# A change to a kernel

A Trainium2 kernel in Tile. Each change is traced through the code before it is run; then its result is given, and at the end why.

## The inputs

The reference program's inputs, by name, type and shape:

~~~text
x: float32 [8, 64, 64, 192]
L0_conv_W_in: float32 [768, 192]
L0_conv_conv_w: float32 [384, 1, 3, 3]
L0_conv_conv_b: float32 [384]
L0_conv_x_proj_weight: float32 [2, 70, 384]
L0_conv_A_logs: float32 [12]
L0_conv_Ds: float32 [12]
L0_conv_dt_bias: float32 [12]
L0_conv_init_states: float32 [12, 64, 32]
L0_conv_W_out: float32 [192, 384]
L0_conv_W1: float32 [768, 192]
L0_conv_b1: float32 [768]
L0_conv_W2: float32 [192, 768]
L0_conv_b2: float32 [192]
L1_conv_bn1_g: float32 [96]
L1_conv_bn1_b: float32 [96]
L1_conv_bn1_m: float32 [96]
L1_conv_bn1_v: float32 [96]
L1_conv_bn2_g: float32 [96]
L1_conv_bn2_b: float32 [96]
L1_conv_bn2_m: float32 [96]
L1_conv_bn2_v: float32 [96]
L1_conv_bn3_g: float32 [96]
L1_conv_bn3_b: float32 [96]
L1_conv_bn3_m: float32 [96]
L1_conv_bn3_v: float32 [96]
L1_conv_conv1_w: float32 [3, 3, 96, 96]
L1_conv_conv1_b: float32 [96]
L1_conv_conv2_w: float32 [3, 3, 96, 96]
L1_conv_conv2_b: float32 [96]
L1_conv_conv3_w: float32 [1, 1, 96, 96]
L1_conv_conv3_b: float32 [96]
L1_conv_ln_g: float32 [96]
L1_conv_ln_b: float32 [96]
L1_conv_in_proj_w: float32 [384, 96]
L1_conv_conv2d_w: float32 [3, 3, 1, 192]
L1_conv_conv2d_b: float32 [192]
L1_conv_x_proj_w: float32 [4, 38, 192]
L1_conv_dt_proj_w: float32 [4, 192, 6]
L1_conv_dt_proj_b: float32 [4, 192]
L1_conv_A_logs: float32 [4, 192, 16]
L1_conv_Ds: float32 [4, 192]
L1_conv_out_norm_g: float32 [192]
L1_conv_out_norm_b: float32 [192]
L1_conv_out_proj_w: float32 [96, 192]
~~~

## The kernel

This version passes the check below. Parts that the changes do not touch are left out, as marked.

~~~python
from contextlib import ExitStack
import concourse.bass as bass
import concourse.tile as tile
from concourse import mybir
from concourse.bass import ds
from concourse.masks import make_identity, make_upper_triangular
from concourse._compat import with_exitstack
F32 = mybir.dt.float32
BF16 = mybir.dt.bfloat16
AF = mybir.ActivationFunctionType
ALU = mybir.AluOpType
PSUM = bass.MemoryType.PSUM
DRAM = bass.MemoryType.DRAM
HH = WW = 64
L = HH * WW
# ... lines 16 to 24 left out
S = 64
Q = 2 * S
NC = L // Q
GC = 8
# ... lines 29 to 31 left out
LC = 1024
# ... lines 33 to 51 left out
class Shared:
    def __init__(self, tc):
        self.tc, self.nc, self.pin = tc, tc.nc, tc.keep_in_program_order
# ... lines 55 to 57 left out
    def one(self, name):
# ... lines 59 to 66 left out
    def pool(self, name, bufs=1):
        return self.tc.tile_pool(name=name, bufs=bufs, side="right")
    def exp_again(self):
        self.pin(self.nc.scalar.preload_act_table_set("natural_log_exp_and_others"))
def setup(cx, cp, dp, p0, p1):
# ... lines 72 to 82 left out
    after = cp.tile([128, 128], F32, tag="after", name="after")
# ... lines 84 to 107 left out
    nc.scalar.activation(k["neg_a0"], k["neg_a0"], AF.Exp)
# ... lines 109 to 140 left out
    nc.scalar.activation(k["neg_a"], k["neg_a"], AF.Exp)
# ... lines 142 to 158 left out
    for n, v in (("eps", 1e-5), ("one", 1.0), ("minus", -1.0)):
        k[n] = cp.tile([128, 1], F32, tag=n, name=n)
        nc.gpsimd.memset(k[n], v)
    for i, bias in (("1", None), ("2", "conv1_b"), ("3", "conv2_b")):
        g, b, m, v = (const(p1[f"bn{i}_{n}"].unsqueeze(1), [CH, 1], f"bn{i}_{n}") for n in "gbmv")
        nc.scalar.activation(v, v, AF.Sqrt, bias=k["eps"][:CH])
        nc.vector.reciprocal(v, v)
        nc.vector.tensor_mul(g, g, v)
        if bias is None:
            nc.vector.tensor_scalar_mul(m, m, -1.0)
        else:
            cb = const(p1[bias].unsqueeze(1), [CH, 1], bias)
# ... lines 171 to 176 left out
    for n, c0, c1 in (("xa", 0, 128), ("xb", 128, DI), ("za", DI, DI + 128), ("zb", DI + 128, 2 * DI)):
        ps = cx.one("ps_b")
# ... lines 179 to 218 left out
def among(gen, calls):
    calls = list(calls)
    for n, cost in enumerate(gen):
# ... lines 222 to 244 left out
def depthwise(cx, pss, diags, pad):
    nc, pin = cx.nc, cx.pin
    for t, (dy, dx) in enumerate(TAPS):
        for i, (ps, diag) in enumerate(zip(pss, diags)):
# ... lines 249 to 258 left out
    cx.pin(cx.nc.sync.dma_start(out=tiles[0], in_=src[0:128]))
    yield None
    for i in range(2):
        cx.pin(cx.nc.sync.dma_start(out=tiles[1][64 * i : 64 * (i + 1)], in_=src[128:C]))
    yield None
def product(cx, outs, weight, cols, xa, xbs):
    nc, pin = cx.nc, cx.pin
    for out, x in zip(outs, xa):
        pin(nc.tensor.matmul(out, lhsT=weight[0][:, cols], rhs=x, start=True, stop=False))
    for b, (out, x) in enumerate(zip(outs, xbs)):
        pin(nc.tensor.matmul(out, lhsT=weight[1][64 * b : 64 * (b + 1), cols], rhs=x, start=False, stop=True))
def conv0(cx, x):
    nc, pin, k = cx.nc, cx.pin, cx.k
    NP, R2 = NB // 2, 2 * RB
    with cx.pool("cw0") as wp, cx.pool("v0", 2) as vp:
        first = [wp.tile([n, WW], F32, tag=f"first{n}", name=f"first{n}") for n in (128, 64)]
        pin(nc.sync.dma_start(out=first[0], in_=x[0:128, 0:WW]))
        pin(nc.sync.dma_start(out=first[1], in_=x[128:C, 0:WW]))
# ... lines 277 to 279 left out
        def load(p):
# ... lines 281 to 285 left out
            for b, n in enumerate((na, nb)):
# ... lines 287 to 294 left out
        def project(p, j):
            pad = pads[j]
            cols = slice(j * 128, (j + 1) * 128)
            if p == 0:
                ps = cx.one("ps_in")
# ... lines 300 to 306 left out
            pss = [cx.one("ps_in") for b in range(2)]
            xa, xb = xts[p]
            product(
                cx, [ps[:, : n * WW] for ps, n in zip(pss, ns)], w_in, cols,
                [xa[:, b * RB * WW : (b * RB + n) * WW] for b, n in enumerate(ns)],
                [xb[64 * b : 64 * (b + 1), : n * WW] for b, n in enumerate(ns)],
            )
            yield 1.8
            for b, n in enumerate(ns):
                rows_in(j, pss[b], n, 2 + b * RB)
            yield 1.8
        def convolve(p, j):
            pss = [cx.one("ps_cv") for i in range(2)]
            yield from depthwise(cx, pss, [diag[0:64, j], diag[64:128, j]], pads[j])
            for i, ps in enumerate(pss):
                xc = xcs[p, 2 * j + i] = vp.tile([128, 512], F32, tag="xc", name="xc", bufs=7)
                pin(nc.scalar.activation(xc, ps, AF.Silu, bias=k["cb"][:, 2 * j + i : 2 * j + i + 1]))
            cx.exp_again()
        def turn(p, q):
            here = slice(q * 128, (q + 1) * 128)
            xo = vp.tile([128, 2, INNER0], F32, tag="xo", name="xo", bufs=3)
            po = vp.tile([128, 2, 2 * NP0], F32, tag="po", name="po")
            for g in range(2):
                ps = cx.one("ps_x")
                for i in range(3):
                    pin(nc.tensor.transpose(ps[:, i * 128 : (i + 1) * 128], xcs[p, 3 * g + i][:, here], k["ident"]))
                pin(nc.scalar.copy(
                    xo[:, :, g * 192 : (g + 1) * 192].rearrange("t b (i c) -> t b i c", i=3),
                    ps[:, : 3 * 128].rearrange("t (i b c) -> t b i c", b=2, c=64),
                ))
                yield 0.6
            pss = [cx.one("ps_p") for b in range(2)]
            for i in range(2 * NJ):
                for b in range(2):
                    side = slice(64 * b, 64 * (b + 1))
                    pin(nc.tensor.matmul(
                        pss[b][:, : 2 * NP0], lhsT=xcs[p, i][side, here], rhs=xp[side, i, :],
                        start=i == 0, stop=i == 2 * NJ - 1,
                    ))
                if i % 3 == 2:
                    yield 1.4
            for b in range(2):
                pin(nc.scalar.copy(po[:, b, :], pss[b][:, : 2 * NP0]))
            yield None
            for rows, t in ((k["xrows"], xo), (k["prows"].rearrange("l k m -> l (k m)"), po)):
                at = p * R2 * WW
                dst = rows[at : at + R2 * WW].rearrange("(b q t) c -> q t b c", b=2, t=128)[q]
                pin(nc.sync.dma_start(out=dst, in_=t))
        w_in = tile_split(wp, "w_in", INNER0)
        yield from load_split(cx, w_in, k["p0_w_in"][:, :INNER0])
        load(0)
        yield None
        pads = [wp.tile([128, R2 + 2, PW], F32, tag=f"pad{j}", name=f"pad{j}") for j in range(NJ)]
        diag = wp.tile([128, NJ, 9, 64], F32, tag="diag", name="diag")
        for j in range(NJ):
            pin(nc.sync.dma_start(out=diag[:, j], in_=k["diag0"][:, j]))
            yield None
        xp = wp.tile([128, 2 * NJ, 2 * NP0], F32, tag="xp0", name="xp0")
        for i in range(2):
            pin(nc.sync.dma_start(
                out=xp[64 * i : 64 * (i + 1)], in_=k["p0_xp"].rearrange("(j p) k m -> p j (k m)", p=64)
            ))
        yield from pause(2)
        for j in range(NJ):
            pin(nc.gpsimd.memset(pads[j], 0.0))
        yield from pause(2)
        load(1)
        yield from pause(2)
        load(1)
        for j in range(NJ):
            yield from project(0, j)
        for p in range(NP):
            for j in range(NJ):
                yield from convolve(p, j)
                if p + 1 < NP and j > 0:
                    yield from project(p + 1, j - 1)
            if p + 1 < NP:
                yield from project(p + 1, NJ - 1)
                if p + 2 < NP:
                    load(p + 2)
            for q in range(4):
                yield from turn(p, q)
def ssd(cx):
    nc, pin, k = cx.nc, cx.pin, cx.k
    K2 = 2 * NH
    chunks = [slice(i * S, (i + 1) * S) for i in range(2)]
    states_of = [slice(d * N0, (d + 1) * N0) for d in range(2)]
    def flat(ap):
        return ap.rearrange("p h c -> p (h c)")
    with cx.pool("g0", 2) as gp, cx.pool("s0", 2) as sp:
        H = sp.tile([2 * N0, NH, HP], F32, tag="H", name="H", bufs=4)
        pin(nc.sync.dma_start(out=H, in_=k["p0_h0"].rearrange("n (h p) -> n h p", p=HP)))
        state = {0: H}
        groups, st = {}, {}
        def group(g):
            both = gp.tile([128, GC, 2, 2, N0], F32, tag="both", name="both")
            raw = gp.tile([128, GC, 2, NH], F32, tag="raw", name="raw")
            for d in range(2):
                for i, (at, dims) in enumerate(token_rows(k["prows"], d, g * GC, GC)):
                    def rows(col, n):
                        return bass.AP(k["prows"].tensor, k["prows"].offset + at + d * NP0 + col, dims + [[1, n]])
                    for bc in range(2):
                        pin(nc.sync.dma_start(out=both[chunks[i], :, bc, d, :], in_=rows(bc * N0, N0)))
                    pin(nc.sync.dma_start(out=raw[chunks[i], :, d, :], in_=rows(2 * N0, NH)))
            yield
            dt, ta, tb, tc, da = (
                gp.tile([128, GC * K2], F32, tag=n, name=n, bufs=2 if n[0] == "d" else 1)
                for n in ("dt", "ta", "tb", "tc", "da")
            )
            by_chunk = "p (c k) -> p c k"
            pin(nc.gpsimd.tensor_add(
                dt.rearrange("p (c d h) -> p c d h", d=2, h=NH), raw,
                bcast(k["dtb0"].rearrange("p (d h) -> p d h", d=2), 1, GC),
            ))
            yield
            pin(nc.scalar.activation(ta, dt, AF.Abs))
            pin(nc.scalar.activation(ta, ta, AF.Exp, scale=-1.0))
            pin(nc.scalar.activation(tb, ta, AF.Identity, bias=k["one"]))
            pin(nc.scalar.activation(tc, tb, AF.Ln))
            pin(nc.scalar.activation(tb, tb, AF.Identity, bias=k["minus"]))
            pin(nc.scalar.activation(dt, dt, AF.Relu))
            yield
            pin(nc.gpsimd.tensor_sub(tb, tb, ta))
            pin(nc.gpsimd.tensor_sub(tc, tc, tb))
            pin(nc.gpsimd.tensor_add(dt, dt, tc))
            pin(nc.gpsimd.tensor_mul(
                da.rearrange(by_chunk, k=K2), dt.rearrange(by_chunk, k=K2), bcast(k["neg_a0"], 1, GC)
            ))
            yield
            upto = gp.tile([128, GC * K2], F32, tag="upto", name="upto")
            toend = gp.tile([128, GC * K2], F32, tag="toend", name="toend")
            for out, w in ((upto, k["tri"]), (toend, k["after"])):
                ps = cx.one("ps_u")
                pin(nc.tensor.matmul(ps[:, : GC * K2], lhsT=w, rhs=da, start=True, stop=True))
                pin(nc.scalar.activation(out, ps[:, : GC * K2], AF.Exp))
            over = gp.tile([2 * N0, 2, GC, NH], F32, tag="over", name="over")
            ps = cx.one("ps_o")
            for i in range(2):
                for d in range(2):
                    pin(nc.tensor.matmul(
                        ps[states_of[d], i * GC * NH : (i + 1) * GC * NH], lhsT=k["ones"][:, i, :],
                        rhs=da.rearrange(by_chunk, k=K2)[:, :, d * NH : (d + 1) * NH], start=True, stop=True,
                    ))
            pin(nc.scalar.activation(over.rearrange("p i c h -> p (i c h)"), ps[: 2 * N0, : 2 * GC * NH], AF.Exp))
            yield
            pin(nc.gpsimd.tensor_mul(toend, toend, dt))
            groups[g] = both, over, *(t.rearrange(by_chunk, k=K2) for t in (dt, da, upto, toend))
        coming = group(0)
        for n in (8, 2, 2, 3, 2):
            next(coming)
            yield from pause(n)
        next(coming, None)
        coming = None
        def fetch(c):
            nonlocal coming
            if c % GC == 1 and c // GC + 1 < NC // GC:
                coming = group(c // GC + 1)
            if coming is not None:
                next(coming, None)
            da = groups[c // GC][3]
            R = sp.tile([128, K2, S], F32, tag="R", name="R", bufs=1)
            pin(nc.gpsimd.tensor_mul(R, bcast(k["upto"], 1, K2), bcast(da[:, c % GC, :], 2, S)))
            st[c] = {"R": R}
            yield 0.0
        def decays(c):
            both = groups[c // GC][0]
            X = sp.tile([128, 2, NH, HP], F32, tag="X", name="X")
            pin(nc.sync.dma_start(out=flat(X[:, 0]), in_=k["xrows"][c * Q : (c + 1) * Q]))
            for i, (at, dims) in enumerate(token_rows(k["xrows"], 1, c, 1)):
                src = bass.AP(k["xrows"].tensor, k["xrows"].offset + at, [dims[0], [1, INNER0]])
                pin(nc.sync.dma_start(out=flat(X[chunks[i], 1]), in_=src))
            ps = cx.one("ps_t")
            for i in range(2):
                pin(nc.tensor.transpose(
                    ps[: 2 * N0, i * Q : (i + 1) * Q], both[:, c % GC, i].rearrange("p d n -> p (d n)"), k["ident"]
                ))
            yield 0.6
            bc = sp.tile([2 * N0, 2, Q], F32, tag="bc", name="bc")
            pin(nc.scalar.copy(bc.rearrange("p i t -> p (i t)"), ps[: 2 * N0, : 2 * Q]))
            M = sp.tile([128, 2, NH, S], F32, tag="M", name="M")
            R = st[c].pop("R")
            for d in range(2):
                ps = cx.one("ps_d")[:, : NH * S]
                pin(nc.tensor.matmul(ps, lhsT=k["after"], rhs=flat(R[:, d * NH : (d + 1) * NH, :]), start=True, stop=False))
                pin(nc.tensor.matmul(ps, lhsT=k["ident16"], rhs=flat(k["hide"]), start=False, stop=True))
                if d == 1:
                    pin(nc.scalar.activation(flat(M[:, 0]), ahead, AF.Exp))
                yield 1.0
                ahead = ps
            pin(nc.scalar.activation(flat(M[:, 1]), ahead, AF.Exp))
            st[c].update(X=X, bc=bc, M=M)
        def weigh(c):
            _, over, dt, _, _, toend = groups[c // GC]
            X, bc, M = (st[c][v] for v in ("X", "bc", "M"))
            pss = [cx.one("ps_g")[:, :S] for d in range(2)]
            for i, here in enumerate(chunks):
                for d, nd in enumerate(states_of):
                    pin(nc.tensor.matmul(pss[d][here], lhsT=bc[nd, 0, here], rhs=bc[nd, 1, here], start=True, stop=True))
            heads = "p d h c -> p (d h) c"
            Hm = sp.tile([2 * N0, NH, HP], F32, tag="H", name="Hm", bufs=4)
            pin(nc.gpsimd.tensor_mul(Hm, state[c], bcast(over[:, 0, c % GC, :], 2, HP)))
            xw = sp.tile([128, 2, NH, HP], F32, tag="xw", name="xw", bufs=1)
            pin(nc.gpsimd.tensor_mul(xw.rearrange(heads), X.rearrange(heads), bcast(toend[:, c % GC, :], 2, HP)))
            yield 0.4
            yield None
            for d in range(2):
                pin(nc.vector.tensor_mul(M[:, d], M[:, d], bcast(pss[d], 1, NH)))
            dtx = sp.tile([128, 2, NH, HP], F32, tag="dtx", name="dtx", bufs=1)
            pin(nc.gpsimd.tensor_mul(dtx.rearrange(heads), X.rearrange(heads), bcast(dt[:, c % GC, :], 2, HP)))
            st[c].update(dtx=dtx, xw=xw, Hm=Hm)
        def outputs(c):
            both, over, _, _, upto, _ = groups[c // GC]
            X, bc, M, xw, dtx, Hm = (st[c].pop(v) for v in ("X", "bc", "M", "xw", "dtx", "Hm"))
            pss = [cx.one("ps_s")[: 2 * N0, :INNER0] for i in range(2)]
            for i, here in enumerate(chunks):
                for d, nd in enumerate(states_of):
                    pin(nc.tensor.matmul(
                        pss[i][nd], lhsT=both[here, c % GC, 0, d, :], rhs=flat(xw[here, d]), start=True, stop=True
# ... lines 525 to 527 left out
            ps = pss[0].rearrange("p (h c) -> p h c", c=HP)
            pin(nc.vector.tensor_add(Hm, ps, Hm))
            Hn = sp.tile([2 * N0, NH, HP], F32, tag="H", name="Hn", bufs=4)
            pin(nc.gpsimd.tensor_mul(Hn, Hm, bcast(over[:, 1, c % GC, :], 2, HP)))
# ... lines 532 to 535 left out
            psh = [cx.one("ps_h")[:, :INNER0] for d in range(2)]
            for i, here in enumerate(chunks):
                for d, nd in enumerate(states_of):
                    pin(nc.tensor.matmul(
                        psh[d][here], lhsT=bc[nd, 1, here], rhs=flat((H, Hm)[i][nd]), start=True, stop=True
# ... lines 541 to 543 left out
            ps = pss[1].rearrange("p (h c) -> p h c", c=HP)
            pin(nc.vector.tensor_add(Hn, ps, Hn))
            yo = sp.tile([128, 2, NH, HP], F32, tag="yo", name="yo")
            for d in range(2):
                ps = psh[d].rearrange("p (h c) -> p h c", c=HP)
                pin(nc.vector.tensor_mul(yo[:, d], ps, bcast(upto[:, c % GC, d * NH : (d + 1) * NH], 2, HP)))
            psy = [cx.one("ps_y")[:, :INNER0] for d in range(2)]
            for d in range(2):
                for h in range(NH):
                    for here in chunks:
                        pin(nc.tensor.matmul(
                            psy[d][here, h * HP : (h + 1) * HP], lhsT=M[here, d, h, :], rhs=dtx[here, d, h, :],
                            start=True, stop=d == 1,
                        ))
                    if d == 0:
                        for here in chunks:
                            pin(nc.tensor.matmul(
                                psy[d][here, h * HP : (h + 1) * HP], lhsT=k["skip0"][here, h, :], rhs=X[here, d, h, :],
# ... lines 562 to 568 left out
        def store(c):
# ... lines 570 to 573 left out
            for i, (at, dims) in enumerate(token_rows(y[1], 1, c, 1)):
# ... lines 575 to 578 left out
def mlp0(cx, x, x1):
    nc, pin, k = cx.nc, cx.pin, cx.k
# ... lines 581 to 584 left out
    with cx.pool("mw0") as wp, cx.pool("m0", 2) as mp:
        gT = wp.tile([128, 2, NJ, T], F32, tag="gT", name="gT")
        h1 = wp.tile([128, NF, 2, T], F32, tag="h1", name="h1")
        tiles = (slice(0, 2), slice(2, 3))
        xs, ys, os = {}, {}, {}
        def both(a, b):
            return [a[:, here] for here in blocks], [b[low] for low in lows]
        def loads(i):
            xs[i] = mp.tile([128, 2 * T], F32, tag="xa", name="xa"), mp.tile([128, T], F32, tag="xb", name="xb")
            ys[i] = [[], []]
            def load_x():
                a, b = xs[i]
                pin(nc.sync.dma_start(out=a, in_=x[0:128, i * 2 * T : (i + 1) * 2 * T]))
                for v, low in enumerate(lows):
                    pin(nc.sync.dma_start(out=b[low], in_=x[128:C, (2 * i + v) * T : (2 * i + v + 1) * T]))
            def load_y(v, d):
                t = mp.tile([128, 2, INNER0], F32, tag=f"y{d}", name=f"y{d}", bufs=4 - 2 * d)
# ... lines 602 to 608 left out
        def gate(i):
            for js in tiles:
                pss = [cx.one("ps_z") for b in range(2)]
                n = js.stop - js.start
                for j in range(n):
                    at = slice(j * T, (j + 1) * T)
                    cols = slice((js.start + j) * 128, (js.start + j + 1) * 128)
                    product(cx, [ps[:, at] for ps in pss], w_z, cols, *both(*xs[i]))
                    if j + 1 < n:
                        yield 1.8
                for b, ps in enumerate(pss):
# ... lines 620 to 623 left out
            cx.exp_again()
        def turn(i):
            for b, (y, _) in enumerate(ys.pop(i)):
                pss = []
                for js in tiles:
                    ps = cx.one("ps_t")
# ... lines 630 to 633 left out
                    pss.append(ps)
                yield 1.2
                yield None
                for js, ps in zip(tiles, pss):
                    g = gT[:, b, js, :].rearrange("p j t -> p (j t)")
                    pin(nc.vector.tensor_mul(g, ps[:, : (js.stop - js.start) * T], g))
        def narrow(weight, n, rhs, psa, psb):
# ... lines 641 to 643 left out
            for f in range(n):
                for b, low in enumerate(lows):
# ... lines 646 to 649 left out
        def project(i):
# ... lines 651 to 653 left out
            psa, psb = (cx.one("ps_o") for v in range(2))
# ... lines 655 to 659 left out
        def expand(i):
            for f in range(0, NF, 2):
                pss = [cx.one("ps_h") for b in range(2)]
                for n in range(2):
                    at = slice(n * T, (n + 1) * T)
                    cols = slice((f + n) * 128, (f + n + 1) * 128)
                    product(cx, [ps[:, at] for ps in pss], w1, cols, *both(*os[i]))
                    if n == 0:
                        yield 1.8
                for n in range(2):
                    for b, ps in enumerate(pss):
                        pin(nc.scalar.activation(
                            h1[:, f + n, b, :], ps[:, n * T : (n + 1) * T], AF.Silu, bias=k["b1"][:, f + n : f + n + 1]
                        ))
                if f == NF - 2:
                    cx.exp_again()
                yield 1.8
        def contract(i):
            oa, ob = os.pop(i)
            psa, psb = (cx.one("ps_m") for v in range(2))
# ... lines 680 to 686 left out
            for v, low in enumerate(lows):
                pin(nc.sync.dma_start(out=x1[128:C, (2 * i + v) * T : (2 * i + v + 1) * T], in_=ob[low]))
        w_z, w1 = (tile_split(wp, n, m) for n, m in (("w_z", INNER0), ("w1", HID)))
        w_out = wp.tile([128, NJ, C], F32, tag="w_out", name="w_out")
        w2 = wp.tile([128, NF, C], F32, tag="w2", name="w2")
# ... lines 692 to 695 left out
        pin(nc.sync.dma_start(out=w_out, in_=k["p0_w_out"].rearrange("(j p) m -> p j m", p=128)))
# ... lines 697 to 700 left out
        pin(nc.sync.dma_start(out=w2, in_=k["p0_w2"].rearrange("(f p) m -> p f m", p=128)))
# ... lines 702 to 716 left out
def conv_branch(cx, xl, short, out, side=None):
    nc, pin, k = cx.nc, cx.pin, cx.k
    with cx.pool("cw1") as wp, cx.pool("a1", 2) as ap:
        pads = [[wp.tile([CH, RB + 2, PW], F32, tag=f"p{c}{i}", name=f"p{c}{i}") for i in range(2)] for c in range(2)]
        xs, ys, os, shs, ws = {}, {}, {}, {}, []
        def conv(ps, pad, w):
            for t, (dy, dx) in enumerate(TAPS):
# ... lines 724 to 736 left out
        def scale(r):
# ... lines 738 to 741 left out
            pin(nc.scalar.activation(
                pad[:, lo:hi, 1 : 1 + WW], xs.pop(r)[:, lo:hi, :], AF.Identity, scale=k["s1"], bias=k["t1"]
            ))
            yield 0.0
        def first(r):
            if r + 2 < NB:
                load(r + 2)
            ps = cx.one("ps_c1")[:CH]
# ... lines 750 to 754 left out
            pin(nc.scalar.activation(pad[:, 1 : 1 + RB, 1 : 1 + WW], psv, AF.Relu, scale=k["s2"], bias=k["t2"]))
            if r > 0:
                pin(nc.scalar.activation(above[:, 1 + RB, 1 : 1 + WW], psv[:, 0, :], AF.Relu, scale=k["s2"], bias=k["t2"]))
# ... lines 758 to 761 left out
        def second(r):
            ps = cx.one("ps_c2")[:CH]
            yield from conv(ps, pads[1][r % 2], ws[1])
            ys[r] = ap.tile([CH, 512], F32, tag="y", name="y")
            pin(nc.scalar.activation(ys[r], ps, AF.Relu, scale=k["s3"], bias=k["t3"]))
            yield 1.2
        def third(r):
            ps = cx.one("ps_c3")[:CH]
            pin(nc.tensor.matmul(ps, lhsT=k["conv3_w"], rhs=ys.pop(r), start=True, stop=True))
            os[r] = ap.tile([CH, 512], F32, tag="o", name="o")
            pin(nc.scalar.activation(os[r], ps, AF.Relu, bias=k["conv3_b"]))
# ... lines 773 to 782 left out
        for n in ("conv1_w", "conv2_w"):
            w = wp.tile([CH, 9, CH], F32, tag=n, name=n)
# ... lines 785 to 793 left out
        cx.side = side
        yield from in_turn(range(NB), scale, first, wait, second, third, add, store)
        while cx.aside():
            yield None
def center(cx, sb, xs, means):
    nc, pin = cx.nc, cx.pin
    n = max(x.shape[0] for x in xs)
    ps = cx.one("ps_mean")
    for i, (x, m) in enumerate(zip(xs, means)):
# ... lines 803 to 806 left out
    for i, x in enumerate(xs):
        pin(nc.vector.tensor_sub(x, x, ps[: x.shape[0]]))
    yield None
    for i, x in enumerate(xs):
# ... lines 811 to 814 left out
def normalize(cx, sb, xs, squares, means):
    nc, pin = cx.nc, cx.pin
    n = max(x.shape[0] for x in xs)
    ps = cx.one("ps_var")
    for i, (x, m) in enumerate(zip(squares, means)):
        pin(nc.tensor.matmul(ps[:n], lhsT=m, rhs=x, start=i == 0, stop=i == len(xs) - 1))
    pin(nc.scalar.activation(ps[:n], ps[:n], AF.Ln, bias=cx.k["eps"][:n]))
    pin(nc.scalar.activation(ps[:n], ps[:n], AF.Exp, scale=-0.5))
# ... lines 823 to 826 left out
def scan_inputs(cx, xr, xn, u):
    nc, pin, k = cx.nc, cx.pin, cx.k
    parts = (("a", 0, 128), ("b", 128, DI))
    R2 = 2 * RB
    with cx.pool("dw") as wp, cx.pool("b1", 2) as bp:
        diag, pads = {}, {}
        for n, c0, c1 in parts:
            size = c1 - c0
            pads[n] = [wp.tile([size, R2 + 2, PW], F32, tag=f"p{n}{i}", name=f"p{n}{i}") for i in range(2)]
        xs, us, sqs = {}, {}, {}
        def load(r):
            xs[r] = bp.tile([CH, 512], F32, tag="xt", name="xt", bufs=5)
# ... lines 839 to 845 left out
        def project(r):
            x = xs.pop(r)
            pin(nc.sync.dma_start(out=xn[:, r * 512 : (r + 1) * 512], in_=x))
            for n, c0, c1 in parts:
                size = c1 - c0
                ps = cx.one("ps_in")[:size]
# ... lines 852 to 854 left out
                bias = k["bias_x" + n][:size]
# ... lines 856 to 858 left out
                pin(nc.scalar.activation(pad[:, at : at + RB, 1 : 1 + WW], psv, AF.Identity, bias=bias))
                if r > 0 and r % 2 == 0:
                    pin(nc.scalar.activation(above[:, 1 + R2, 1 : 1 + WW], psv[:, 0, :], AF.Identity, bias=bias))
# ... lines 862 to 865 left out
        def convolve(r):
            n, groups = (("a", (0, 1)), ("b", (2,)))[r % 2]
            pss = [cx.one("ps_cv") for i in groups]
            yield from depthwise(cx, pss, [diag[n][64 * i : 64 * (i + 1)] for i in range(len(groups))], pads[n][r // 2 % 2])
            us[r] = []
            for i, ps in zip(groups, pss):
                o = bp.tile([128, 512], F32, tag="u", name="u", bufs=5)
                pin(nc.scalar.activation(o, ps, AF.Silu, bias=k["dwb"][:, i : i + 1]))
                us[r].append((i, o))
            cx.exp_again()
# ... lines 876 to 884 left out
        for n, c0, c1 in parts:
            diag[n] = wp.tile([c1 - c0, 9, 64], F32, tag="diag" + n, name="diag" + n)
# ... lines 887 to 893 left out
def transposed(cx, u):
    nc, pin = cx.nc, cx.pin
    with cx.pool("t1") as tp:
        wholes = []
        for n, src in enumerate((u[0], u[2][0:64])):
            wholes.append(tp.tile([src.shape[0], L], F32, tag=f"whole{n}", name=f"whole{n}"))
        def load(n, q):
            here = slice(q * L // 4, (q + 1) * L // 4)
            pin(nc.sync.dma_start(out=wholes[n][:, here], in_=(u[0], u[2][0:64])[n][:, here]))
# ... lines 903 to 906 left out
        for whole, dst in zip(wholes, (u[1], u[2][64:128])):
            for q in range(4):
                w0 = q * WW // 4
                part = tp.tile([whole.shape[0], L // 4], F32, tag="part", name="part", bufs=3)
# ... lines 911 to 918 left out
        pin(nc.sync.dma_start(out=front[0][0], in_=front.pop(0)[1]))
def scan_sums(cx, y, u):
    nc, pin, k = cx.nc, cx.pin, cx.k
# ... lines 922 to 927 left out
    with cx.pool("t2") as tp:
# ... lines 929 to 931 left out
        ):
            whole = tp.tile([128, L], F32, tag="whole", name="whole")
            for q in range(4):
                here = cols(q, L // 4)
                pin(nc.sync.dma_start(out=whole[:size, here], in_=seconds[0][:, here]))
                if size < 128:
                    pin(nc.sync.dma_start(out=whole[size:, here], in_=seconds[1][:, here]))
# ... lines 939 to 941 left out
            else:
                others = []
                for q in range(NB + 1):
                    if q < NB:
                        others.append(tp.tile([128, 512], F32, tag="p1", name="p1", bufs=2))
                        pin(nc.sync.dma_start(out=others[q], in_=seconds[1][:, cols(q, 512)]))
                    yield from slots(3 if q == 0 else 1)
                    if q > 0:
                        here = cols(q - 1, 512)
                        pin(nc.gpsimd.tensor_add(whole[:, here], whole[:, here], others[q - 1]))
            def load(r):
                part = tp.tile([128, 512], F32, tag="part", name="part", bufs=3)
                pin(nc.sync.dma_start(out=part[:size], in_=firsts[0][:, cols(r, 512)]))
                vt = tp.tile([size, 512], F32, tag="vt", name="vt", bufs=2)
# ... lines 956 to 959 left out
                p1 = tp.tile([128, 512], F32, tag="p1", name="p1", bufs=2)
# ... lines 961 to 964 left out
            for r in range(NB):
                (part, terms), coming = coming, load(r + 1) if r + 1 < NB else None
                yield from slots(1)
                ps = cx.one("ps_sum")[:size]
                for i, (w, t) in enumerate(terms):
# ... lines 970 to 977 left out
def scan_outputs(cx, y, xn, short, out):
    nc, pin, k = cx.nc, cx.pin, cx.k
    parts = (("a", 0, 128), ("b", 128, DI))
    with cx.pool("e1", 2) as ep:
        st = {}
        def cols(r):
            return slice(r * 512, (r + 1) * 512)
        means = [k["m192"], k["m192"][: DI - 128]]
        def load(r):
            st[r] = {}
            for n, src in (("a", y[0]), ("b", y[2][0:64])):
                v = st[r][n] = ep.tile([src.shape[0], 512], F32, tag="v" + n, name="v" + n, bufs=7)
                pin(nc.sync.dma_start(out=v, in_=src[:, cols(r)]))
            if r == 0:
                yield from pause(6)
            yield 0.0
        def mean(r):
            x = st[r]["xn"] = ep.tile([CH, 512], F32, tag="xn", name="xn", bufs=3)
            pin(nc.sync.dma_start(out=x, in_=xn[:, cols(r)]))
            st[r]["sq"] = yield from center(cx, ep, [st[r]["a"], st[r]["b"]], means)
        def norm(r):
            yield from normalize(cx, ep, [st[r]["a"], st[r]["b"]], st[r].pop("sq"), means)
        def gate(r):
            x = st[r].pop("xn")
            for n in "ab":
                v = st[r][n]
                pin(nc.scalar.activation(v, v, AF.Identity, scale=k["out_norm_g" + n], bias=k["out_norm_b" + n]))
            for n, c0, c1 in parts:
                size = c1 - c0
                ps = cx.one("ps_z")[:size]
                pin(nc.tensor.matmul(ps, lhsT=k["in_proj"][:, DI + c0 : DI + c1], rhs=x, start=True, stop=True))
                z = st[r]["z" + n] = ep.tile([size, 512], F32, tag="z" + n, name="z" + n)
                pin(nc.scalar.activation(z, ps, AF.Silu, bias=k["bias_z" + n][:size]))
                if n == "b":
                    cx.exp_again()
                yield 1.2
            sh = st[r]["sh"] = ep.tile([CH, 512], F32, tag="sh", name="sh", bufs=3)
            pin(nc.sync.dma_start(out=sh, in_=short[:, cols(r)]))
        def apply(r):
            for n in "ab":
                pin(nc.gpsimd.tensor_mul(st[r][n], st[r][n], st[r].pop("z" + n)))
            yield 0.0
        def project(r):
            ps = cx.one("ps_o")[:CH]
            pin(nc.tensor.matmul(ps, lhsT=k["out_a"], rhs=st[r]["a"], start=True, stop=False))
            pin(nc.tensor.matmul(ps, lhsT=k["out_b"], rhs=st[r]["b"], start=False, stop=True))
            yield 2.4
            yield None
            o = st[r]["o"] = ep.tile([CH, 512], F32, tag="o", name="o")
            pin(nc.vector.tensor_add(o, ps, st[r]["sh"]))
        def store(r):
            pin(nc.sync.dma_start(out=out[:, cols(r)], in_=st.pop(r)["o"]))
            yield 0.0
        def ahead(r):
            yield 0.0
        yield from in_turn(range(NB), load, ahead, mean, norm, gate, apply, project, store)
class Beside:
    def __init__(self, cx):
        self.cx, self.stages, self.credit, self.rate, self.costs = cx, [], 0.0, 0.0, {}
    def add(self, gen):
        self.stages.append(gen)
    def spread_over(self, halves, own):
        work = sum(self.costs.get(gen.__name__, 40.0) for gen in self.stages)
        self.rate = own / halves + work / (halves - 13 * len(self.stages))
    def half(self):
        self.cx.aside()
        self.credit = min(self.credit, self.rate) + self.rate
        while self.credit > 0.0 and self.stages:
            for cost in self.stages[0]:
                if cost is None:
                    return
                self.credit -= cost
                if self.credit <= 0.0:
                    return
            self.stages.pop(0)
    def spend(self, cost):
        self.credit -= cost
    def finish(self):
        for gen in self.stages:
            total = sum(cost or 0.0 for cost in gen)
            self.costs.setdefault(gen.__name__, total)
        self.stages = []
def selective_scan(cx, us, ys, beside, images, start_image, tail):
    nc, tc, pin, k = cx.nc, cx.tc, cx.pin, cx.k
    AHEAD, BEHIND = 4, 2
    halves = [slice(q * 512, (q + 1) * 512) for q in range(LC // 512)]
    steps = []
    for image in range(images):
        steps += [(image, 0, s) for s in range(L // LC)] + [(image, 1, s) for s in reversed(range(L // LC))]
    tiles = [(m, t) for m in range(len(steps)) for t in (0, 2, 1)]
    units = [(n, i) for n in range(len(tiles)) for i in range(UN)]
    U = len(units)
    per_image = U // images
    def order(ap, g):
        return reversed_free(ap) if g == 1 else ap
    def repeated(rows, inner):
        n = rows.shape[0]
        row, col = [list(d) for d in rows.ap]
        dims = [row, [0, 128 // n]] if inner else [[0, 128 // n], row]
        return bass.AP(rows.tensor, rows.offset, dims + [col])
    with (
        tc.tile_pool(name="w1", bufs=1) as wp,
        tc.tile_pool(name="n1", bufs=2) as np_,
        tc.tile_pool(name="carry", bufs=2) as cp,
        tc.tile_pool(name="dr1", bufs=2, space=DRAM) as dp,
        tc.tile_pool(name="ps1w", bufs=2, space=PSUM) as pw,
    ):
        u_of, rows_of, bc_of, delta_of, du_of, carries = {}, {}, {}, {}, {}, {}
        dAs, dBs, hs, late = {}, {}, {}, []
        def load(m, t):
            image, g, s = steps[m]
            u = wp.tile([128, LC], F32, tag=f"u{t}", name=f"u{t}")
            pin(nc.sync.dma_start(out=u, in_=us(image)[t][:, s * LC : (s + 1) * LC]))
            u_of.setdefault(m, []).append(u)
        def project(m):
            image, g, s = steps[m]
            if s == (0, L // LC - 1)[g]:
                carries[image, g] = cp.tile([128, 3, UN], F32, tag="carry", name="carry")
                pin(nc.gpsimd.memset(carries[image, g], 0.0))
            rows = wp.tile([NXP, LC], F32, tag="rows", name="rows")
            for here in halves:
                ps = cx.one("ps_xp")
                for t in range(3):
                    pin(nc.tensor.matmul(
                        ps[:NXP], lhsT=k["xp"][:, g, t, :], rhs=u_of[m][t][:, here], start=t == 0, stop=t == 2
                    ))
                    beside.spend(1.2)
                    yield
                pin(nc.scalar.copy(rows[:, here], ps[:NXP]))
            yield
            yield
            bcd = dp.tile([4 * NS, LC], F32, tag="bcd", name="bcd")
            pin(nc.sync.dma_start(out=bcd, in_=rows[0 : 4 * NS]))
            rows_of[m] = rows, bcd
        def lay(m, e, i):
            t = wp.tile([128, LC], F32, tag=f"bc{i}{e}", name=f"bc{i}{e}")
            at = NS * (2 * i + e)
            pin(nc.sync.dma_start(out=t, in_=repeated(rows_of[m][1][at : at + NS], True)))
            bc_of.setdefault((m, e), []).append(t)
        def prepare(n):
            m, t = tiles[n]
            image, g, s = steps[m]
            rows = rows_of[m][0]
            bias = k["dtb"][:, g, t : t + 1]
            dl, e, w, b = (wp.tile([128, LC], F32, tag=v, name=v) for v in ("dl", "e", "w", "b"))
            pss = [cx.one("ps_dt") for here in halves]
            for ps, at, here in zip(pss, DTS, halves):
                took = slice(at, at + 2 * RK)
                pin(nc.tensor.matmul(ps, lhsT=k["dtw"][took, g, t, :], rhs=rows[took, here], start=True, stop=True))
# ... lines 1127 to 1134 stand in the diff
            yield 4
            pin(nc.scalar.activation(b, w, AF.Ln))
            pin(nc.scalar.activation(w, w, AF.Identity, bias=k["minus"]))
            yield 5
            pin(nc.gpsimd.tensor_sub(w, w, e))
            yield 6
            pin(nc.gpsimd.tensor_sub(b, b, w))
            yield 8
            pin(nc.gpsimd.tensor_add(dl, dl, b))
            yield 10
            du = wp.tile([128, LC], F32, tag="e", name="du")
            pin(nc.gpsimd.tensor_mul(du, dl, u_of[m][t]))
            yield 12
            dld = dp.tile([128, LC], F32, tag="dld", name="dld")
            pin(nc.sync.dma_start(out=dld, in_=dl))
            delta_of[n] = dld
            yield 13
            terms = wp.tile([128, 3, LC], BF16, tag="terms", name="terms")
            pin(nc.scalar.copy(terms[:, 0, :], du))
            yield 15
            pin(nc.gpsimd.tensor_sub(du, du, terms[:, 0, :]))
            yield 16
            pin(nc.scalar.copy(terms[:, 1, :], du))
            yield 18
            pin(nc.gpsimd.tensor_sub(terms[:, 2, :], du, terms[:, 1, :]))
            yield 21
            dud = dp.tile([3, 128, LC], BF16, tag="dud", name="dud")
            pin(nc.sync.dma_start(out=dud.rearrange("s p l -> p s l"), in_=terms))
            yield 24
            dus = np_.tile([128, UN // 2, 512], BF16, tag="dus", name="dus")
            for half in range(2):
                for odd in range(2):
                    at = 32 * (2 * odd + half)
                    for v in range(3):
                        pin(nc.sync.dma_start(
                            out=dus[at + UD * v : at + UD * (v + 1)],
                            in_=dud[v].rearrange("(i odd c) l -> odd c i l", odd=2, c=UD)[odd][:, :, halves[half]],
                        ))
                if half == 0:
                    yield 26
            du_of[n] = dus
        def fetch(q):
            n, i = units[q]
            dAs[q] = np_.tile([128, LC], F32, tag="dA", name="dA", bufs=AHEAD + 1)
            pin(nc.sync.dma_start(out=dAs[q], in_=repeated(delta_of[n][UD * i : UD * (i + 1)], False)))
        def decay(q):
            n, i = units[q]
            m, t = tiles[n]
            pin(nc.scalar.activation(dAs[q], dAs[q], AF.Exp, scale=k["neg_a"][:, steps[m][1], t, i : i + 1]))
        def spread(q):
            n, i = units[q]
            dBs[q] = pw.tile([128, 2, 512], F32, tag="w", name="dB")
            for half in range(2):
                at = 32 * (2 * (i % 2) + half)
                pin(nc.tensor.matmul(
                    dBs[q][:, half, :], lhsT=k["spread"][at : at + 3 * UD, :], rhs=du_of[n][at : at + 3 * UD, i // 2, :],
                    start=True, stop=True,
                ))
        def of(q):
            n, i = units[q]
            m, t = tiles[n]
            image, g, _ = steps[m]
            return *bc_of[m, (i // 8 if t == 2 else t)], carries[image, g][:, t, i : i + 1], 0 if g == 1 else LC - 1, g
        def weigh(q):
            dBs[q] = dBs[q].rearrange("p a b -> p (a b)")
            pin(nc.vector.tensor_mul(dBs[q], dBs[q], of(q)[0]))
        def scan(q):
            _, C_, carry, last, g = of(q)
            dA, dB = dAs.pop(q), dBs.pop(q)
            h = hs[q] = np_.tile([128, LC], F32, tag="h", name="h", bufs=4 + BEHIND + 1)
            pin(nc.vector.tensor_tensor_scan(order(h, g), order(dA, g), order(dB, g), carry, ALU.mult, ALU.add))
            rest = slice(1, LC) if last == 0 else slice(0, LC - 1)
            pin(nc.gpsimd.tensor_mul(h[:, rest], h[:, rest], C_[:, rest]))
        def carry_on(q):
            _, C_, carry, last, _ = of(q)
            end = hs[q][:, last : last + 1]
            pin(nc.scalar.copy(carry, end))
            pin(nc.scalar.activation(end, end, AF.Identity, scale=C_[:, last : last + 1]))
        def gather(q):
            n, i = units[q]
            m, t = tiles[n]
            image, g, s = steps[m]
            y = np_.tile([128, LC], F32, tag="y", name="y")
            for here in halves:
                ps = cx.one("acc")
                for v in range(4):
                    pin(nc.tensor.matmul(
                        ps[32 * v : 32 * (v + 1)], lhsT=k["gather"], rhs=hs[q - 3 + v][:, here], start=True, stop=True
                    ))
                beside.spend(1.6)
                yield
                pin(nc.scalar.copy(y[:, here], ps))
            for v in range(4):
                del hs[q - 3 + v]
            late.append((ys(image)[g][t][UD * (i - 3) : UD * (i + 1), s * LC : (s + 1) * LC], y))
        def store():
            rows, y = late.pop()
            for v in range(4):
                pin(nc.sync.dma_start(out=rows[UD * v : UD * (v + 1)], in_=y[32 * v : 32 * v + UD]))
        cx.exp_again()
        for t in range(3):
            load(0, t)
        for _ in project(0):
            pass
        for i in range(2):
            lay(0, 0, i)
        for _ in prepare(0):
            pass
        for q in range(AHEAD):
            fetch(q)
        for q in range(2):
            decay(q)
        spread(0)
        coming, due, following, gathering = None, 0, None, iter(())
        for q in range(U + BEHIND):
            n, at = divmod(q, UN)
            if q < U:
                m, t = tiles[n]
                if q == 0 or q == U - per_image + 2 * BEHIND:
                    start_image(q // per_image, 2 * (per_image - 24))
                if at == 0:
                    coming, due = prepare(n + 1) if n + 1 < len(tiles) else None, 0
                if at in (4, 5):
# ... lines 1258 to 1272 left out
                if q + AHEAD < U:
                    fetch(q + AHEAD)
# ... lines 1275 to 1277 left out
            if (q - BEHIND) % 4 == 3 and q > BEHIND:
                gathering = gather(q - BEHIND)
            if (q - BEHIND) % 4 == 1 and q > BEHIND + 1:
# ... lines 1281 to 1303 left out
def vision_mamba_pair_kernel(ctx: ExitStack, tc: tile.TileContext, x: bass.AP, p0: dict, p1: dict, out: bass.AP):
    B = x.shape[0]
    cx = Shared(tc)
    cp = ctx.enter_context(tc.tile_pool(name="c", bufs=1))
    dp = ctx.enter_context(tc.tile_pool(name="d", bufs=1, space=DRAM))
    d2 = ctx.enter_context(tc.tile_pool(name="d2", bufs=2, space=DRAM))
    x1 = dp.tile([B, C, L], F32, tag="x1", name="x1")
    cx.singles = [ctx.enter_context(tc.tile_pool(name="ps", bufs=4, space=PSUM))]
# ... lines 1312 to 1338 left out
    with tc.tile_pool(name="ps_a", bufs=4, space=PSUM) as more:
# ... lines 1340 to 1348 left out
    def start_image(b, halves):
        stages(b + 1)
        beside.spread_over(halves, 450.0)
# ... lines 1352 to 1403 left out
def kernel(**inputs):
# ... lines 1405 to 1421 left out
    p0, p1 = ({n: dram(f"in_{i}_{n}_dram", a) for n, a in d.items()} for i, d in enumerate(layers))
# ... lines 1423 to 1428 left out
~~~

## The check

Each version is built for the chip and then run in the instruction-level simulator with its race detector on. The run must end, and the outputs must be finite and agree with the reference within bounds. A version can fail by a data race, a semaphore race, a deadlock, NaN or inf, wrong values, a read of memory that it has not written, or a refusal by the build. The simulator fills memory that was never written with NaN and refuses most reads of bytes that still belong to an earlier tile. Tile gives a tile its slot at its first write; tiles of one tag take their slots in the order in which the code first writes them, while other ready work may be reordered; a deadlock over slots is found when the kernel is built.

## Change 1, to the kernel above

~~~diff
--- before.py
+++ after.py
@@ -1127,8 +1127,7 @@
             beside.spend(1.2)
             for i, (ps, here) in enumerate(zip(pss, halves)):
                 yield 1 + i
-                pin(nc.scalar.activation(e[:, here], ps, AF.Abs, bias=bias))
-                pin(nc.scalar.activation(dl[:, here], ps, AF.Relu, bias=bias))
+                pin(nc.scalar.activation(dl[:, here], ps, AF.Softplus, bias=bias))
             yield 3
             pin(nc.scalar.activation(e, e, AF.Exp, scale=-1.0))
             pin(nc.scalar.activation(w, e, AF.Identity, bias=k["one"]))
~~~

### Trace

1. The diff has one hunk, in `prepare(n)`.
   - It removes `activation(e[:, here], ps, AF.Abs, bias=bias)`, which read a half's `ps_dt` bank and wrote half of the tile with tag `e`.
   - It replaces the `AF.Relu` into `dl[:, here]` with `AF.Softplus` from the same bank with the same bias.
   - Tags, shapes, `halves`, yields and the matmuls before it are unaltered. `e` is [128, 1024] F32, 4096 bytes per partition, in pool `w1` with `bufs=1`.

2. Operands of the new instruction. `dl[:, here]` is [128, 512] F32 in SBUF and `ps` is one 2 KiB bank of F32. ScalarE reads PSUM and writes SBUF, so memory and dtype are legal. `bias` is `k["dtb"][:, g, t : t + 1]`, one value per partition, as before. The loop `for i, (ps, here) in enumerate(zip(pss, halves))` runs for i=0 (columns 0 to 511) and i=1 (512 to 1023), so both halves of `dl` are written. Each PSUM bank now has one reader instead of two; the remaining reader still follows its matmul through a tile dependency. No wait was written by hand, so none is orphaned.

3. Is `Softplus` available to the builder? The Trainium skill's ScalarE page lists some functions and ends the list with an ellipsis; it does not say whether Softplus is among them. It does say that a back-end pass puts a load before an activation that needs another set. `cx.exp_again()` only preloads a set. A build refusal over this name stays possible and cannot be shown from the printed lines.

4. Who now writes `e` before `pin(nc.scalar.activation(e, e, AF.Exp, scale=-1.0))`? The tile is made by `dl, e, w, b = (wp.tile(...) for v in ("dl", "e", "w", "b"))`. Between that line and the Exp the printed code has the matmuls into `pss`, the spend, the loop and `yield 3`. The matmuls write `ps`; the loop now writes only `dl`. In the earlier version the two Abs instructions filled columns 0 to 511 and 512 to 1023. With them gone, no line writes a byte of `e`. The Exp is therefore both the first access and the first write of this tile, and its input is the same 4096 bytes per partition.

5. First trip, n=0, run by `for _ in prepare(0): pass`. Pool `w1` has just been opened, and tag `e` has had no earlier generation: `du = wp.tile(..., tag="e", name="du")` comes later, after `yield 10`. The slot is thus either SBUF that nothing wrote, which the simulator holds as NaN, or bytes that an earlier pool's tile left, which it refuses to have read. Neither case makes the input valid.

6. Middle trip, n=1. Tag `e` with one slot passes from e(0) to du(0) to e(1). Could e(1) take valid data from du(0)? No: it is a new tile whose first access reads the slot, and those bytes are du(0)'s leftovers. The read belongs to the wrong tile. The last trip, over n = len(tiles) - 1, has the same shape. The fault is thus on every trip and not on some schedule.

7. What follows from it? `activation(w, e, AF.Identity, bias=k["one"])`, then Ln into `b`, `tensor_sub(w, w, e)`, `tensor_sub(b, b, w)`, `tensor_add(dl, dl, b)`. NaN in `e` would reach `dl`, then `dld`, `dA` and `h`. So NaN is the downstream form of the same fault.

8. Would the values be right with a valid `e`? `dl` was Relu(x), to which `b`, a corrected ln(1 + exp(-|x|)), is added; the sum is softplus(x). Now `dl` is already softplus(x) and the addition remains. At x = 0 with a proper `e` = 1, `dl` would be ln 2 + ln 2 = 1.39 instead of 0.69. The rewrite leaves the old tail in place, so the values would also be wrong, but only after step 5 is met.

9. Deadlock over the slot of `e`? e(0) is written by the Exp and last read by `tensor_sub(w, w, e)` at `yield 5`; du(0) is first written after `yield 10`. e(1) is first written only in the next `prepare`. The writes stay in code order and releases precede them; this closes at the `du = wp.tile(` line's position.

10. Ranking. Certain on every schedule and earliest: the Exp in `prepare(0)` reads `e`, which no instruction has written. NaN propagation and the doubled correction lie behind it; a refusal over Softplus, or over a tile read before its first write, is possible but unshown. The version is forecast to fail with a read of unwritten or foreign memory.

Verdict before the run: it reads memory that it has not written, or goes out of bounds (chance of passing: 2 in 100).

### Result

The version read memory that it had not written, or went out of bounds.

~~~text
RuntimeError: Attempt to read data for sbuf tensor e_6488 (id: 602) accessed memory that's uninitialized
~~~

## Trying a fix

Steps 4 and 5 found it: `e_6488`, id 602, is the tile named `e`, which the Exp reads after its two Abs writers went. Step 8's doubled correction must go too. Since `dl` already holds softplus, the repair drops the whole tail rather than refilling `e`.

~~~diff
--- before.py
+++ after.py
@@ -1120,5 +1120,5 @@
             rows = rows_of[m][0]
             bias = k["dtb"][:, g, t : t + 1]
-            dl, e, w, b = (wp.tile([128, LC], F32, tag=v, name=v) for v in ("dl", "e", "w", "b"))
+            dl = wp.tile([128, LC], F32, tag="dl", name="dl")
             pss = [cx.one("ps_dt") for here in halves]
             for ps, at, here in zip(pss, DTS, halves):
@@ -1130,15 +1130,8 @@
                 pin(nc.scalar.activation(dl[:, here], ps, AF.Softplus, bias=bias))
             yield 3
-            pin(nc.scalar.activation(e, e, AF.Exp, scale=-1.0))
-            pin(nc.scalar.activation(w, e, AF.Identity, bias=k["one"]))
             yield 4
-            pin(nc.scalar.activation(b, w, AF.Ln))
-            pin(nc.scalar.activation(w, w, AF.Identity, bias=k["minus"]))
             yield 5
-            pin(nc.gpsimd.tensor_sub(w, w, e))
             yield 6
-            pin(nc.gpsimd.tensor_sub(b, b, w))
             yield 8
-            pin(nc.gpsimd.tensor_add(dl, dl, b))
             yield 10
             du = wp.tile([128, LC], F32, tag="e", name="du")
~~~

No instruction reads `e`, `w` or `b` any more; tag "e" serves only `du`, whose multiply writes it whole. `dl` holds softplus in both halves before `dld` and `du` read it, and every yield keeps its number. Two tags of 4096 bytes per partition disappear, so space cannot run short. The remaining risk is Softplus itself: its accuracy for strongly negative inputs and its table set, neither of which the first run's message settles. Chance of passing: 80 in 100.

The patched version passed the check.

The pass shows that the patched version has no further fault that the check finds; it was not run on a chip. The patch cures the fault: the unwritten read is gone, and so is the tail that would have corrected `dl` twice. It keeps `AF.Softplus` and gives up no part of the change. The pass bears out Softplus within the check's bounds only. That the doubled tail alone would fail was not tested.

## Why change 1 failed

The rule comes from the check, and the message shows it applied: bytes are written before they are read. In the starting kernel the two Abs activations met it, one for each half of the columns.

A chip would be harmed (not run). The Exp would take whatever bytes SBUF held, and `tensor_add(dl, dl, b)` would carry them into `dl`. By the code, even a valid `e` would leave `dl` with its correction added twice.

The trace in hindsight. The forecast before the run was right. Steps 4 and 5 decided it, and they hold.

The result settles the doubt of step 3: the build got past `AF.Softplus`, since the failure came at a read in the run. The message calls the memory uninitialized. The NaN of step 7 was not reached, because the read itself was refused.

Step 8's second fault was never met by a run, since the patched version removes the tail together with the read.

To carry over. When a change fuses several instructions into one, list each tile the removed ones wrote and find its next reader. A surviving in-place operation such as `activation(e, e, ...)` reads before it writes, and a leftover correction tail applies twice.
